# A change to a kernel

A Trainium2 kernel in raw Bass. Each change is traced through the code before it is run; then its result is given, and at the end why.

## The inputs

From the reference program:

~~~python
kernel_name = 'mk_seq_postln_d2_jaxref_r8_5dfd17'
~~~

The reference program's inputs, by name, type and shape:

~~~text
L0_attn_x: float32 [2, 1024, 128]
L0_attn_basis_q: float32 [32, 128]
L0_attn_phase_q: float32 [128, 32]
L0_attn_amp_q: float32 [128, 32]
L0_attn_basis_k: float32 [32, 128]
L0_attn_phase_k: float32 [128, 32]
L0_attn_amp_k: float32 [128, 32]
L0_attn_basis_v: float32 [32, 128]
L0_attn_phase_v: float32 [128, 32]
L0_attn_amp_v: float32 [128, 32]
L0_attn_basis_o: float32 [32, 128]
L0_attn_phase_o: float32 [128, 32]
L0_attn_amp_o: float32 [128, 32]
L0_ffn_router_w: float32 [128, 8]
L0_ffn_w1: float32 [8, 128, 512]
L0_ffn_b1: float32 [8, 512]
L0_ffn_w2: float32 [8, 512, 128]
L0_ffn_b2: float32 [8, 128]
L0_ffn_sw1: float32 [128, 512]
L0_ffn_sb1: float32 [512]
L0_ffn_sw2: float32 [512, 128]
L0_ffn_sb2: float32 [128]
L1_attn_W_in: float32 [128, 512]
L1_attn_conv_w: float32 [256, 1, 4]
L1_attn_conv_b: float32 [256]
L1_attn_W_x: float32 [256, 40]
L1_attn_W_dt: float32 [8, 256]
L1_attn_b_dt: float32 [256]
L1_attn_A_log: float32 [256, 16]
L1_attn_D: float32 [256]
L1_attn_W_out: float32 [256, 128]
L1_ffn_cn_w1: float32 [128, 128]
L1_ffn_cn_b1: float32 [128]
L1_ffn_cn_w2: float32 [128, 64]
L1_ffn_cn_b2: float32 [64]
L1_ffn_cn_w3: float32 [64, 32]
L1_ffn_cn_b3: float32 [32]
L1_ffn_cn_w4: float32 [32, 1]
L1_ffn_cn_b4: float32 [1]
L1_ffn_gc_w1: float32 [128, 64]
L1_ffn_gc_b1: float32 [64]
L1_ffn_gc_w2: float32 [64, 32]
L1_ffn_gc_b2: float32 [32]
L1_ffn_gc_w3: float32 [32, 1]
L1_ffn_gc_b3: float32 [1]
L1_ffn_adaptive_range: float32 [1]
~~~

## The kernel

This version passes the check below. Parts that the changes do not touch are left out, as marked.

~~~python
from contextlib import ExitStack
import concourse.bass as bass
from concourse import mybir
F32 = mybir.dt.float32
BF16 = mybir.dt.bfloat16
I32 = mybir.dt.int32
ALU = mybir.AluOpType
ACT = mybir.ActivationFunctionType
AX = mybir.AxisListType.X
P = 128
B, L, C = 2, 1024, 128
NTOK = B * L
NT = NTOK // P
CH = 512
NCH = NTOK // CH
HEADS, HD, HARM = 16, 8, 32
UNITS = B * HEADS
ROWS = 9 * HD
TOP = 8 * HD
UNIT_LOADED, TWIN_LOADED = 6 * 16, 4 * 16
ALL_UNITS = UNITS // 4 * UNIT_LOADED
KT = L // P
SCALE = HD ** -0.5
EPS = 1e-5
TWO_PI = 6.283185307179586
PI_HI = 6.28125
PI_MID = 0.0019350051879882812
PI_LO = TWO_PI - PI_HI - PI_MID
ROUND = 12582912.0
EXP, FF, CAP = 8, 512, 640
FT, ST = FF // P, CAP // P
SLOTS = EXP * CAP
SHARED_SCALE = 0.1
EXP_FLOOR = -87.3
GATE_EPS = 1.1920929e-07
DIN, ST_N, TAPS, RANK = 256, 16, 4, 8
DT = DIN // P
SCANS = B * DT * ST_N
HRING = 4
LOG_RATE_MAX = 80.0
CYCLES = 3
NET_LOADS = 22
NET_STEPS = 6
ARENA = 33 * 1024
B1_ROW, SB1_ROW, CONVB_ROW, BDT_ROW, D_ROW, CNB1_ROW, BROWS = 0, 32, 36, 38, 40, 42, 43
NPROB = 4
ITEMS, T_AT = 17, 4
MAXT_READ = 16 + T_AT + 1
LAST_READ = 16 + ITEMS + ITEMS * (UNITS - 2) + 1
class Chain:
    def __init__(self, eng, sem):
        self.eng, self.sem, self.n = eng, sem, 0
    def __call__(self, ins):
        self.mark(ins)
        self.wait()
    def mark(self, ins):
        ins.then_inc(self.sem, 1)
        self.n += 1
        return ins
    def wait(self):
        self.eng.wait_ge(self.sem, self.n)
def build(nc, a, out):
    ctx = ExitStack()
    with ctx:
        def sb(name, shape, dt=F32):
            return ctx.enter_context(nc.sbuf_tensor(name, shape, dt))
        def sem(name):
            return ctx.enter_context(nc.semaphore(name))
        def dram(name, shape, dt=F32):
            return nc.dram_tensor(name, shape, dt, kind="Internal").ap()
        pair = [ctx.enter_context(nc.psum_tensor(f"pair{i}", [P, 2 * CH], F32)) for i in range(4)]
        bank = [pair[i // 2][:, (i % 2) * CH:(i % 2 + 1) * CH] for i in range(8)]
# ... lines 73 to 82 left out
        ident = sb("ident", [P, P])
        ident_b = sb("ident_b", [P, P], BF16)
        xnum = sb("xnum", [P, NT, C + 1])
        xres = xnum[:, :, 0:C]
# ... lines 87 to 94 left out
        AR = sb("arena", [P, ARENA])
        used = [0]
        def ar(nfloat):
            at = used[0]
            used[0] += nfloat
            assert used[0] <= ARENA, used[0]
            return AR[:, at:at + nfloat]
# ... lines 102 to 138 left out
        before = sb("before", [P, P], BF16)
# ... lines 140 to 144 left out
        R = {n: sb("r_" + n, [P, EXP, NT]) for n in ("lg", "ls", "ex", "gates", "t1", "t2")}
        RW = {n: sb("rw_" + n, [P, 2, EXP, NT]) for n in ("mask", "incl", "pos", "keep", "t")}
# ... lines 147 to 185 left out
        U_PAIR, GATE_PAIR, DELTA_PAIR, BC_PAIR = (0, 1, 0, 3), (2, 3, 2, 2), (0, 3, 2, 0), (1, 1)
# ... lines 187 to 192 left out
        wout = sb("wout", [P, DT, C])
        sel = sb("sel", [96, 2 * ST_N, P], BF16)
        cw1, cw2, cw3, cw4 = (sb(f"cw{j + 1}", [P, n]) for j, n in enumerate((P, P // 2, P // 4, 1)))
        cb2, cb3, cb4 = sb("cb2", [P, 1]), sb("cb3", [P, 1]), sb("cb4", [P, 1])
        gw = [sb(f"gw{j}", sh) for j, sh in ((1, [P, 64]), (2, [64, 32]), (3, [32, 1]))]
        gb1, gb2, gb3 = sb("gb1", [64, 1]), sb("gb2", [32, 1]), sb("gb3", [P, 1])
        w4b, gw3b = sb("w4b", [P, P]), sb("gw3b", [32, P])
        rng = sb("rng", [P, 1])
        sgn = sb("sgn", [P, 1])
        gmean = sb("gmean", [P, 2, B])
        g1, g2, gf = sb("g1", [64, B]), sb("g2", [32, B]), sb("gf", [P, B])
        c_in = sb("c_in", [P, 4, B])
        ln_stats = sb("ln_stats", [P, NT, 6])
        lnv = sb("lnv", [P, NT, 2])
        def one(tile, g):
            return tile[:, bass.ds(g, 1), :].rearrange("p o n -> p (o n)")
        S = {}
        def s_(name):
            if name not in S:
                S[name] = sem(name)
            return S[name]
        def ln_start(dve, v, ch, t0, n):
            for t in range(t0, t0 + n):
                ch.mark(v.bn_stats(ln_stats[:, t, :], xres[:, t, :]))
            ch.wait()
            for t in range(t0, t0 + n):
                ch.mark(v.bn_aggr(lnv[:, t, :], ln_stats[:, t, :]))
            ch.wait()
            v.tensor_scalar(lnv[:, t0:t0 + n, 1], lnv[:, t0:t0 + n, 1], EPS, None, ALU.add).then_inc(s_("ln_var"), 1)
        def ln_end(dve, v, ch, t0, n, count, ready):
            dve.wait_ge(s_("ln_sqrt"), count)
            ch(v.reciprocal(lnv[:, t0:t0 + n, 1], lnv[:, t0:t0 + n, 1]))
            for t in range(t0, t0 + n):
                last = v.tensor_scalar(xres[:, t, :], xres[:, t, :], lnv[:, t, 0:1], lnv[:, t, 1:2], ALU.subtract, ALU.mult)
                last.then_inc(s_(ready), 1)
        block = ctx.enter_context(nc.Block())
        @block.sync
        def _(sp):
# ... lines 231 to 256 left out
            def column(t):
                return t.rearrange("(p o) -> p o", o=1)
            def everywhere(t):
                return bass.AP(tensor=t.tensor, offset=0, ap=[[0, P], [1, 1]])
            for dst, src in [(cw1[:, :], a[f + "cn_w1"]), (cw2[:, :], a[f + "cn_w2"])] + \
# ... lines 262 to 264 left out
                    [(cb3[32 * j:32 * j + 32, :], column(a[f + "cn_b3"])) for j in range(4)] + \
                    [(gw[j][:, :], a[f + f"gc_w{j + 1}"]) for j in range(3)] + \
                    [(gb1[:, :], column(a[f + "gc_b1"])), (gb2[:, :], column(a[f + "gc_b2"])),
                     (cb4[:, :], everywhere(a[f + "cn_b4"])), (gb3[:, :], everywhere(a[f + "gc_b3"])),
                     (rng[:, :], everywhere(a[f + "adaptive_range"]))]:
                sp.dma_start(dst, src).then_inc(s_("net_loaded"), 16)
# ... lines 271 to 292 left out
            def load_max(count, slot, m):
                sp.wait_ge(s_("ring_read"), count)
                sp.dma_start(qbuf[96:99, slot, :], mT[0:24, m, :]).then_inc(s_(f"max_loaded{slot}"), 16)
            def load_heads(u, n, loaded):
                row, b = (u % HEADS) * HD, u // HEADS
                for par in range(2):
                    src = bass.AP(tensor=head_out_d.tensor, offset=(u * 2 + par) * (HD + 1) * L,
                                  ap=[[2 * (HD + 1) * L, n], [L, HD], [1, L]])
                    sp.dma_start(o_par[row:row + n * HD, par, b * L:(b + 1) * L], src).then_inc(s_(loaded), 16)
            def load_dens(b, loaded):
                for par in range(2):
                    src = bass.AP(tensor=head_out_d.tensor, offset=((b * HEADS * 2 + par) * (HD + 1) + HD) * L,
                                  ap=[[L // 4, 4], [2 * (HD + 1) * L, HEADS], [1, L // 4]])
                    sp.dma_start(den[64 * b:64 * b + 64, par, :], src).then_inc(s_(loaded), 16)
# ... lines 307 to 353 left out
            def load_weights(e, s):
                sp.dma_start(w1r[:, s, :], bass.AP(tensor=a["L0_ffn_w1"].tensor, offset=e * C * FF, ap=[[FF, C], [1, FF]]))\
                    .then_inc(s_(f"expert_loaded{s}"), 16)
                sp.dma_start(w2r[:, s, :, :], bass.AP(tensor=a["L0_ffn_w2"].tensor, offset=e * FF * C,
                                                      ap=[[C, P], [P * C, FT], [1, C]])).then_inc(s_(f"expert_loaded{s}"), 16)
            def load_slots(e, s):
                sp.dma_start(xer[:, s, :, :], bass.AP(tensor=slot_x_d.tensor, offset=e * CAP * (C + 1),
                                                      ap=[[C + 1, P], [P * (C + 1), ST], [1, C + 1]]))\
                    .then_inc(s_(f"slots_loaded{s}"), 16)
# ... lines 363 to 368 left out
            def expert_io(i, s):
                e = 2 * i + s
                sp.wait_ge(s_("xeT_done"), e + 1)
                sp.wait_ge(s_("number_kept"), e + 1)
                load_slots(e + 2, s)
                sp.wait_ge(s_("ye_ready"), e + 2)
                load_weights(e + 2, s)
# ... lines 376 to 395 left out
            def twist(i, h):
                sp.wait_ge(s_("state_ready"), NCH * i + 2 * h + 2)
                for dst, src in ((0, 64), (64, 0)):
                    sp.dma_start(tw_in[dst:dst + 64, 2 * h:2 * h + 2, :].rearrange("p c n -> p (c n)"),
                                 xT[src:src + 64, h * L:(h + 1) * L]).then_inc(s_(f"loaded{h}"), 16)
# ... lines 401 to 409 left out
        def _(pool):
# ... lines 411 to 422 left out
            pool.wait_ge(s_("qk_cleared"), 1)
            ch(g.memset(ident_b[:], 0.0))
            ch(g.affine_select(out=ident_b[:], in_=ident_b[:], compare_op=ALU.not_equal, fill=1.0, base=0,
                               pattern=[[-1, P]], channel_multiplier=1))
            ch.mark(g.memset(neg1[:, :], -1.0))
            ch(g.memset(vst[:, :, :, :], 0.0))
            ch(g.memset(vst[:, :, :, HD:HD + 1], 1.0))
            def stage_v(u, s):
                src = vtok[:, :, :, :, :].rearrange("p b h k d -> p (b h) k d")
                return g.tensor_copy(vst[:, s, :, 0:HD], src[:, bass.ds(u, 1), :, :].rearrange("p o k d -> p (o k) d"))
# ... lines 433 to 454 left out
                def __init__(self, start):
                    self.start, self.n = start, 0
                def __call__(self, ins):
                    ins.then_inc(s_("pool_chain"), 1)
                    self.n += 1
                    pool.wait_ge(s_("pool_chain"), self.start + self.n)
# ... lines 461 to 483 left out
            split_max(0, 0, ch)
            ch(g.memset(sel[:], 0.0))
            split_max(1, 1, ch)
            def clear_sel(q):
                ch(g.affine_select(out=sel[:], in_=sel[:], compare_op=ALU.not_equal, fill=1.0, base=-32 * q,
                                   pattern=[[-1, 2 * ST_N], [0, P]], channel_multiplier=1))
            def make_expand():
# ... lines 491 to 533 left out
            def scatter_y(s, k):
                g.indirect_dma_start(out=picked_d[:, :],
                                     out_offset=bass.IndirectOffsetOnAxis(ap=back_i[:, s, k:k + 1], axis=0),
                                     in_=yer[:, s, k, :], in_offset=None).then_inc(s_(f"ye_stored{s}"), 16)
# ... lines 538 to 569 left out
            def finish_delta(q):
                g.tensor_tensor(delta[:, q, :], delta[:, q, :], sp_l[:, q, :], ALU.add).then_inc(s_("later_terms"), 1)
            def finish_du(q):
                pool.wait_ge(s_("later_terms"), 2 * q - 1)
                g.tensor_tensor(du[:, q, :], delta[:, q, :], uu[:, q, :], ALU.mult).then_inc(s_("later_terms"), 1)
# ... lines 575 to 591 left out
        def _(act):
# ... lines 593 to 625 left out
            def exps(G, kt, w):
                act.wait_ge(s_("st_done"), G + 2)
                act.wait_ge(s_("probs_free"), G + 1)
                sc.activation(probs[:, kt % NPROB, :], st_pair[kt % 2][:, :], ACT.Exp, scale=SCALE)\
                    .then_inc(s_("exp_done"), 1)
# ... lines 631 to 641 left out
                sc.copy(pvs[:, s % 2, :], pv_bank).then_inc(s_("pv_copied"), 1)
                if last and s == 3:
                    act.wait_ge(s_("pv_copied"), UNITS + 1)
                    for qh in range(2):
                        dst = bass.AP(tensor=head_out_d.tensor, offset=(u * 2 + 1) * (HD + 1) * L + qh * CH,
                                      ap=[[L, HD + 1], [1, CH]])
                        act.dma_start(dst, pvs[64 + 32 * qh:64 + 32 * qh + HD + 1, 1, :]).then_inc(s_("head_stored1"), 16)
            with act.Fori(0, UNITS // 4 - 1) as i:
                for s in range(4):
                    unit(i, s, False)
            for s in range(4):
                unit(UNITS // 4 - 1, s, True)
            for b in range(B):
                for gi in (2 * b, 2 * b + 1):
                    act.wait_ge(s_("ln_var"), gi + 1)
                    sc.activation(lnv[:, 4 * gi:4 * gi + 4, 1], lnv[:, 4 * gi:4 * gi + 4, 1], ACT.Sqrt).then_inc(s_("ln_sqrt"), 1)
                for c in (2 * b, 2 * b + 1):
                    act.wait_ge(s_("xT_done"), 1 * NCH + c + 1)
                    sc.copy(xT[:, c * CH:(c + 1) * CH], bank[c][:, :]).then_inc(s_("x_turned"), 1)
            act.wait_ge(s_("biasT_ready"), 1)
            act.wait_ge(s_("logits_shifted"), 1)
            sc.activation(R["ex"][:, :, :], R["ls"][:, :, :], ACT.Exp).then_inc(s_("gate_exp"), 1)
            for c in range(NCH):
                if c >= 2:
                    act.wait_ge(s_("shared_done"), c - 1)
                for f in range(FT):
                    act.wait_ge(s_("shared_up"), c * FT + f + 1)
                    sc.activation(hsT[:, c % 2, f, :], bank[f][:, :], ACT.Silu, bias=biasT[:, SB1_ROW + f:SB1_ROW + f + 1])\
                        .then_inc(s_("shared_act"), 1)
            def expert_act(i, s):
                e = 2 * i + s
                act.wait_ge(s_("ye_done"), e + 1)
                for f in range(FT):
                    act.wait_ge(s_("up_done"), FT * e + f + 1)
                    sc.activation(hT[:, f, :].rearrange("p (h n) -> p h n", h=2),
                                  pair[1 + f % 2][:, :].rearrange("p (h n) -> p h n", h=2)[:, :, 0:CAP // 2],
                                  ACT.Silu, bias=biasT[:, bass.ds(FT * e + f, 1)]).then_inc(s_("up_act"), 1)
            with act.Fori(0, EXP // 2) as i:
                for s in range(2):
                    expert_act(i, s)
            act.wait_ge(s_("mask_ready"), 3)
            for gi in range(1, 4):
                act.wait_ge(s_(f"picked{gi}"), 2 * 16)
                for tt in range(4 * gi, 4 * gi + 4):
                    ins = sc.activation(picked[:, 0, tt, :], picked[:, 0, tt, :], ACT.Identity, scale=rt2[:, 4, 0, tt:tt + 1])
                ins.then_inc(s_("first_scaled"), 1)
            def copy_x2T(c):
                act.wait_ge(s_("xT_done"), 2 * NCH + c + 1)
                sc.copy(xT[:, c * CH:(c + 1) * CH], bank[c][:, :]).then_inc(s_("x_turned"), 1)
            for gi in range(4):
                act.wait_ge(s_("ln_var"), 4 + gi + 1)
                sc.activation(lnv[:, 4 * gi:4 * gi + 4, 1], lnv[:, 4 * gi:4 * gi + 4, 1], ACT.Sqrt).then_inc(s_("ln_sqrt"), 1)
                if gi >= 2:
                    copy_x2T(gi - 2)
            def last_tap(q):
                d = q % DT
                act.wait_ge(s_("u_in_done"), q + 1)
                sc.activation(uu[:, q, :], pair[U_PAIR[q]][:, :], ACT.Identity, bias=biasT[:, CONVB_ROW + d:CONVB_ROW + d + 1],
                              scale=convw[:, d, TAPS - 1:TAPS]).then_inc(s_("last_tap"), 1)
            def silu_gate(q):
                act.wait_ge(s_("gate_done"), q + 1)
                sc.activation(gate[:, q, :], pair[GATE_PAIR[q]][:, :], ACT.Silu).then_inc(s_("gate_ready"), 1)
            def silu_u(q):
                act.wait_ge(s_("taps_done"), q + 1)
                sc.activation(uu[:, q, :], uu[:, q, :], ACT.Silu).then_inc(s_("u_ready"), 1)
            def bc_part1(b):
                act.wait_ge(s_("bc_done"), b + 1)
                sl, src = slice(b * L, (b + 1) * L), pair[BC_PAIR[b]]
                sc.copy(low[96:96 + RANK, sl], src[96:96 + RANK, :]).then_inc(s_("low_ready"), 1)
                sc.copy(b_rows[0:ST_N, sl], src[0:ST_N, :]).then_inc(s_("bc_1"), 1)
                sc.copy(bc_parts[0:96, sl], src[0:96, :]).then_inc(s_("bc_1"), 1)
            def bc_part2(b):
                act.wait_ge(s_("bc_rest"), b + 1)
                sl = slice(b * L, (b + 1) * L)
                sc.copy(bc_p2[0:96, sl], bc_r[0:96, sl]).then_inc(s_("bc_2"), 1)
            def exp_abs(q):
                act.wait_ge(s_("delta_done"), q + 1)
                bias = biasT[:, BDT_ROW + q % 2:BDT_ROW + q % 2 + 1]
                sc.activation(sp_l[:, q, :], pair[DELTA_PAIR[q]][:, :], ACT.Abs, bias=bias).then_inc(s_("sp_abs"), 1)
                act.wait_ge(s_("sp_abs"), q + 1)
                sc.activation(du[:, q, :], sp_l[:, q, :], ACT.Exp, scale=-1.0).then_inc(s_("sp_exp"), 1)
            last_tap(0)
            copy_x2T(2)
            copy_x2T(3)
            silu_gate(0)
            last_tap(1)
            silu_u(0)
            silu_gate(1)
            last_tap(2)
            silu_gate(2)
            silu_u(1)
            last_tap(3)
            silu_u(2)
            bc_part1(0)
            silu_gate(3)
            silu_u(3)
            bc_part2(0)
            act.wait_ge(s_("rate_step"), 1)
            sc.activation(alog[:, :, :], alog[:, :, :], ACT.Exp).then_inc(s_("rate_step"), 1)
            exp_abs(0)
            bc_part1(1)
            exp_abs(1)
            exp_abs(2)
            bc_part2(1)
            exp_abs(3)
            for q in range(B * DT):
                act.wait_ge(s_("sp_exp"), q + 1)
                act.wait_ge(s_("sp_w_ready"), q + 1)
                sc.activation(sp_l[:, q, :], sp_w[:, q, :], ACT.Ln).then_inc(s_("sp_ln"), 1)
            act.wait_ge(s_("rate_step"), 3)
            act.wait_ge(s_("sp_relu"), B * DT)
            for k in range(SCANS):
                q, n = k // ST_N, k % ST_N
                if q == 0 and n == 0:
                    act.wait_ge(s_("first_terms"), 1)
                if q > 0 and n == 0:
                    act.wait_ge(s_("later_terms"), 2 * q - 1)
                if k >= 2:
                    act.wait_ge(s_("h_ready"), k - 1)
                sc.activation(dA_pair[k % 2][:, :], delta[:, q, :], ACT.Exp, scale=alog[:, q % DT, n:n + 1])\
                    .then_inc(s_("dA_ready"), 1)
            def copy_x3T(c):
                act.wait_ge(s_("xT_done"), 3 * NCH + c + 1)
                sc.copy(xT[:, c * CH:(c + 1) * CH], bank[c][:, :]).then_inc(s_("state_ready"), 1)
            for gi in range(4):
                act.wait_ge(s_("ln_var"), 8 + gi + 1)
                sc.activation(lnv[:, 4 * gi:4 * gi + 4, 1], lnv[:, 4 * gi:4 * gi + 4, 1], ACT.Sqrt).then_inc(s_("ln_sqrt"), 1)
                if gi >= 2:
                    copy_x3T(gi - 2)
            copy_x3T(2)
            copy_x3T(3)
            act.wait_ge(s_("net_loaded"), NET_LOADS * 16)
            def global_act(n, dst, src, function, bias, scale=1.0):
                act.wait_ge(s_("global_mm"), n + 1)
                sc.activation(dst, src, function, bias=bias, scale=scale).then_inc(s_("global_act"), 1)
            def gelu1(i, h, k):
                act.wait_ge(s_(f"net_mm{h}"), NET_STEPS * i + k + 1)
                sc.activation(m1[:, 2 * h + k, :], bank[2 * h + k][:, :], ACT.Gelu, bias=biasT[:, CNB1_ROW:CNB1_ROW + 1])\
                    .then_inc(s_(f"net_act{h}"), 1)
            def gelu2(i, h):
                act.wait_ge(s_(f"net_mm{h}"), NET_STEPS * i + 3)
                sc.activation(m2[:, h, :], bank[4 + h][:, :], ACT.Gelu, bias=cb2[:, :]).then_inc(s_(f"net_act{h}"), 1)
            def gelu3(i, h):
                rows = slice(64 * h, 64 * h + 64)
                act.wait_ge(s_(f"net_mm{h}"), NET_STEPS * i + 4)
                sc.activation(m3[rows, :], bank[6][rows, :], ACT.Gelu, bias=cb3[rows, :]).then_inc(s_(f"net_act{h}"), 1)
            def tanh(i, h):
                for k in range(2):
                    act.wait_ge(s_(f"net_mm{h}"), NET_STEPS * i + 4 + k + 1)
                    act.wait_ge(s_("state_ready"), NCH * i + 2 * h + 2)
                    sc.activation(tf[:, 2 * h + k, :], bank[2 * h + k][:, :], ACT.Tanh, bias=cb4[:, :], scale=0.5)\
                        .then_inc(s_(f"net_act{h}"), 1)
            gelu1(0, 0, 0)
            gelu1(0, 0, 1)
            act.wait_ge(s_("mean_ready"), 1)
            global_act(0, g1[:, :], bank[7][0:64, 0:B], ACT.Gelu, gb1[:, :])
            gelu2(0, 0)
            global_act(1, g2[:, :], bank[7][0:32, 0:B], ACT.Gelu, gb2[:, :])
            gelu3(0, 0)
            global_act(2, gf[:, :], bank[7][:, 0:B], ACT.Tanh, gb3[:, :], 0.5)
            for i in range(CYCLES):
                if i > 0:
                    gelu3(i, 0)
                gelu1(i, 1, 0)
                gelu1(i, 1, 1)
                tanh(i, 0)
                gelu2(i, 1)
                if i + 1 < CYCLES:
                    gelu1(i + 1, 0, 0)
                gelu3(i, 1)
                if i + 1 < CYCLES:
                    gelu1(i + 1, 0, 1)
                    gelu2(i + 1, 0)
                tanh(i, 1)
            for gi in range(4):
                act.wait_ge(s_("ln_var"), 12 + gi + 1)
                sc.activation(lnv[:, 4 * gi:4 * gi + 4, 1], lnv[:, 4 * gi:4 * gi + 4, 1], ACT.Sqrt).then_inc(s_("ln_sqrt"), 1)
        @block.vector
        def _(dve):
            v = nc.vector
            ch = Chain(dve, s_("dve_chain"))
            dve.wait_ge(s_("phase_loaded"), 4 * 16)
            ph = wph[:, :, :].rearrange("p j h -> p (j h)")
            ch(v.tensor_scalar(wtmp[:, 1, :], ph, 1.0 / TWO_PI, 0.25, ALU.mult, ALU.add))
            ch(v.tensor_scalar(wtmp[:, 0, :], wtmp[:, 1, :], ROUND, None, ALU.add))
            ch(v.tensor_scalar(wtmp[:, 1, :], wtmp[:, 0, :], ROUND, None, ALU.subtract))
            ch(v.scalar_tensor_tensor(wtmp[:, 0, :], wtmp[:, 1, :], -PI_HI, ph, ALU.mult, ALU.add))
            ch(v.scalar_tensor_tensor(wtmp[:, 2, :], wtmp[:, 1, :], -PI_MID, wtmp[:, 0, :], ALU.mult, ALU.add))
            ch(v.scalar_tensor_tensor(wtmp[:, 0, :], wtmp[:, 1, :], -PI_LO, wtmp[:, 2, :], ALU.mult, ALU.add))
            ch(v.tensor_scalar(wtmp[:, 2, :], wtmp[:, 0, :], TWO_PI / 4, 3.1415925, ALU.add, ALU.min))
            v.tensor_scalar(wtmp[:, 0, :], wtmp[:, 2, :], -3.1415925, None, ALU.max).then_inc(s_("args_ready"), 1)
            for c in range(1, NCH, 2):
                dve.wait_ge(s_("xT_done"), c + 1)
                v.tensor_copy(xT[:, c * CH:(c + 1) * CH], bank[c][:, :]).then_inc(s_("xT_copied_v"), 1)
            dve.wait_ge(s_("sin_done"), 1)
            dve.wait_ge(s_("amp_loaded"), 4 * 16)
            v.tensor_tensor(wtmp[:, 2, :], wtmp[:, 1, :], wam[:, :, :].rearrange("p j h -> p (j h)"), ALU.mult)\
                .then_inc(s_("wcos_ready"), 1)
            dve.wait_ge(s_("wcosT_done"), 1)
            v.tensor_copy(wcosT[:], bank[4][:, 0:P]).then_inc(s_("wcos_ready"), 1)
            dve.wait_ge(s_("weff_done"), 1)
            for j in range(4):
                v.tensor_copy(weff[:, j, :], bank[4 + j][:, 256:256 + C]).then_inc(s_("weff_copied"), 1)
            dve.wait_ge(s_("weff_done"), 2)
            v.tensor_copy(biasT[:, :], bank[5][:, 0:BROWS]).then_inc(s_("biasT_ready"), 1)
            n = 0
            for b in range(B):
                for w, split in ((0, q_split), (1, k_split)):
                    for c in (2 * b, 2 * b + 1):
                        dve.wait_ge(s_("part1_done"), n + 1)
                        if n >= 4:
                            dve.wait_ge(s_("split_done"), n - 3)
                        v.tensor_tensor(resid[:, n % 4, :], bank[4 * w + c][:, :], split[:, 0, c * CH:(c + 1) * CH],
                                        ALU.subtract).then_inc(s_("resid_done"), 1)
                        dve.wait_ge(s_("resid_done"), n + 1)
                        dve.wait_ge(s_("part2_done"), n + 1)
                        v.tensor_tensor(split[:, 2, c * CH:(c + 1) * CH], resid[:, n % 4, :],
                                        split[:, 1, c * CH:(c + 1) * CH], ALU.subtract).then_inc(s_("split_done"), 1)
                        n += 1
            def reduce_pass(v_unit, mslot, item0, maxT_slot):
                item = item0
                for n in range(16):
                    if n == T_AT and maxT_slot is not None:
                        dve.wait_ge(s_("ring_full"), item + 1)
                        v.tensor_copy(mT[0:24, maxT_slot, :], ring_bank[item % 3][0:24, 0:P]).then_inc(s_("ring_read"), 1)
                        item += 1
                    dve.wait_ge(s_("ring_full"), item + 1)
                    v.reduce_max(mx[:, mslot, n // 2, n % 2:n % 2 + 1], ring_bank[item % 3], AX).then_inc(s_("ring_read"), 1)
                    item += 1
                if v_unit >= 2:
                    dve.wait_ge(s_("max_split"), v_unit - 1)
                dve.wait_ge(s_("ring_read"), item)
                v.tensor_tensor(rowmax[:, mslot, :], mx[:, mslot, :, 0], mx[:, mslot, :, 1], ALU.max)\
                    .then_inc(s_("max_ready"), 1)
            reduce_pass(0, 0, 0, None)
            reduce_pass(1, 1, 16, 0)
            def normalise(b, dens, spread_banks):
                rows, sl = slice(64 * b, 64 * b + 64), slice(b * L, (b + 1) * L)
                dve.wait_ge(s_(dens), (4, 2)[b] * 16)
                ch(v.tensor_tensor(den[rows, 0, :], den[rows, 0, :], den[rows, 1, :], ALU.add))
                v.reciprocal(den[rows, 1, :], den[rows, 0, :]).then_inc(s_("recip_ready"), 1)
                dve.wait_ge(s_(f"o_loaded{b}"), 4 * 16)
                ch(v.tensor_tensor(o_par[:, 0, sl], o_par[:, 0, sl], o_par[:, 1, sl], ALU.add))
                for h in range(2):
                    c = 2 * b + h
                    dve.wait_ge(s_("recip_spread"), c + 1)
                    v.tensor_tensor(onorm[:, c * CH:(c + 1) * CH], o_par[:, 0, c * CH:(c + 1) * CH], spread_banks[h],
                                    ALU.mult).then_inc(s_("onorm_ready"), 1)
            def project(b, out_banks):
                for h in range(2):
                    gi = 2 * b + h
                    dve.wait_ge(s_("attn_done"), gi + 1)
                    xg = xres[:, 4 * gi:4 * gi + 4, :]
                    ch(v.tensor_tensor(xg, xg, out_banks[h].rearrange("p (t c) -> p t c", t=4), ALU.add))
                    ln_start(dve, v, ch, 4 * gi, 4)
            def unit(i, s, last):
                u = 4 * i + s
                dve.wait_ge(s_(f"max_loaded{(s - 1) % 4}"), 16 * (i + (1 if s else 0)) + 16)
                if not (last and s >= 2):
                    reduce_pass(u + 2, s % 2, 33 + ITEMS * u, (s + 1) % 2)
                elif s == 2:
                    dve.wait_ge(s_("ring_full"), 33 + ITEMS * u + 1)
                    v.tensor_copy(mT[0:24, 1, :], ring_bank[0][0:24, 0:P]).then_inc(s_("ring_read"), 1)
                    normalise(0, "o_loaded0", bank[1:3])
                else:
                    project(0, bank[0:2])
            for i in range(UNITS // 4):
                for s in range(4):
                    unit(i, s, i == UNITS // 4 - 1)
            for gi in range(2):
                ln_end(dve, v, ch, 4 * gi, 4, gi + 1, "x1_ready")
            normalise(1, "den_loaded1", bank[5:7])
            project(1, (bank[7], bank[5]))
            for gi in range(2, 4):
                ln_end(dve, v, ch, 4 * gi, 4, gi + 1, "x1_ready")
            et = lambda ap: ap.rearrange("p e t -> p t e")
            over_e = lambda ap: ap.unsqueeze(1).to_broadcast([P, EXP, NT])
            lg, ls, ex, gates, t1, t2 = (R[n][:, :, :] for n in ("lg", "ls", "ex", "gates", "t1", "t2"))
            mask, incl, pos, keep, tw = (RW[n][:, :, :, :] for n in ("mask", "incl", "pos", "keep", "t"))
            dve.wait_ge(s_("logits_done"), 1)
            ch(v.tensor_copy(lg, bank[4][:, 0:NT * EXP].rearrange("p (t e) -> p e t", e=EXP)))
            ch(v.reduce_max(rt[:, 0, :], et(lg), AX))
            v.tensor_tensor(ls, lg, over_e(rt[:, 0, :]), ALU.subtract).then_inc(s_("logits_shifted"), 1)
            dve.wait_ge(s_("logits_shifted"), 1)
            ch(v.scalar_tensor_tensor(t1, ls, 0.0, rank[:, :, :], ALU.is_equal, ALU.mult))
            ch(v.reduce_max(rt[:, 1, :], et(t1), AX))
            ch(v.tensor_tensor(mask[:, 0], t1, over_e(rt[:, 1, :]), ALU.is_equal))
            v.tensor_copy(mask_b[:, 0], mask[:, 0]).then_inc(s_("mask_ready"), 1)
            def place(w):
                et2 = lambda ap: ap.rearrange("p (e t) -> p e t", e=EXP)
                flat = lambda ap: ap.rearrange("p e t -> p (e t)")
                earlier, totals = bank[5 + 2 * w][:, 0:EXP * NT], bank[5 + 2 * w][:, EXP * NT:2 * EXP * NT]
                dve.wait_ge(s_("places_done"), w + 1)
                ch(v.tensor_tensor_scan(flat(incl[:, w]), carry[:, :], totals, 0.0, ALU.mult, ALU.add))
                ch(v.tensor_tensor(tw[:, w], incl[:, w], et2(totals), ALU.subtract))
                ch(v.tensor_tensor(pos[:, w], tw[:, w], et2(earlier), ALU.add))
                if w == 0:
                    ch.mark(v.tensor_scalar(cap1[:, :], incl[:, 0, :, NT - 1], float(CAP), None, ALU.min))
                else:
                    ch(v.tensor_tensor(pos[:, 1], pos[:, 1], cap1[:, :].unsqueeze(2).to_broadcast([P, EXP, NT]), ALU.add))
                ch.mark(v.scalar_tensor_tensor(flat(keep[:, w]), flat(pos[:, w]), float(CAP), flat(mask[:, w]), ALU.is_lt, ALU.mult))
                ch(v.tensor_tensor(tw[:, w], pos[:, w], first[:, :, :], ALU.add))
                ch(v.tensor_tensor(tw[:, w], tw[:, w], keep[:, w], ALU.mult))
                ch(v.tensor_reduce(rt2[:, 0, w], et(tw[:, w]), AX, ALU.add))
                v.tensor_tensor(slot_i[:, w], rt2[:, 0, w], spill[:, :], ALU.add).then_inc(s_("slot_ready"), 1)
            place(0)
            ch(v.tensor_scalar(t2, ls, EXP_FLOOR, None, ALU.max))
            ch(v.scalar_tensor_tensor(t1, mask[:, 0], EXP_FLOOR, t2, ALU.mult, ALU.add))
            ch(v.reduce_max(rt[:, 2, :], et(t1), AX))
            ch(v.tensor_tensor(t2, t1, over_e(rt[:, 2, :]), ALU.is_equal))
            ch(v.tensor_tensor(t1, t2, rank[:, :, :], ALU.mult))
            ch(v.reduce_max(rt[:, 3, :], et(t1), AX))
            ch(v.tensor_tensor(mask[:, 1], t1, over_e(rt[:, 3, :]), ALU.is_equal))
            v.tensor_copy(mask_b[:, 1], mask[:, 1]).then_inc(s_("mask_ready"), 1)
            dve.wait_ge(s_("gate_exp"), 1)
# ... lines 957 to 1040 left out
            def bc_rest(b):
                sl = slice(b * L, (b + 1) * L)
                dve.wait_ge(s_("bc_1"), 2 * b + 2)
                v.tensor_tensor(bc_r[0:96, sl], pair[BC_PAIR[b]][0:96, :], bc_parts[0:96, sl], ALU.subtract)\
                    .then_inc(s_("bc_rest"), 1)
            def bc_split(b):
                sl = slice(b * L, (b + 1) * L)
                dve.wait_ge(s_("bc_2"), b + 1)
                dve.wait_ge(s_("bc_rest"), b + 1)
                ch(v.tensor_copy(bc_parts[32:64, sl], bc_p2[32:64, sl]))
                v.tensor_tensor(bc_parts[64:96, sl], bc_r[64:96, sl], bc_p2[64:96, sl], ALU.subtract)\
                    .then_inc(s_("bc_ready"), 1)
# ... lines 1053 to 1080 left out
            def scan(k):
                dve.wait_ge(s_("dA_ready"), k + 1)
                dve.wait_ge(s_("dBu_ready"), k + 1)
                if k >= HRING:
                    dve.wait_ge(s_("y_added"), k - HRING + 1)
                v.tensor_tensor_scan(hh[:, k % HRING, :], dA_pair[k % 2][:, :], dBu[:, k % HRING, :], 0.0, ALU.mult, ALU.add)\
                    .then_inc(s_("h_ready"), 1)
            def weigh(k):
                dve.wait_ge(s_("h_ready"), k + 1)
                dve.wait_ge(s_("c_ready"), k + 1)
                v.tensor_tensor(hh[:, k % HRING, :], hh[:, k % HRING, :], c_pair[:, :], ALU.mult)\
                    .then_inc(s_("hc_ready"), 1)
            def finish_y(q):
                d = q % DT
                dve.wait_ge(s_("y_added"), ST_N * (q + 1))
                v.scalar_tensor_tensor(uu[:, q, :], uu[:, q, :], biasT[:, D_ROW + d:D_ROW + d + 1], y_pair[:, :],
                                       ALU.mult, ALU.add).then_inc(s_("y_read"), 1)
                dve.wait_ge(s_("y_read"), q + 1)
                v.tensor_tensor(gate[:, q, :], gate[:, q, :], uu[:, q, :], ALU.mult).then_inc(s_("y_ready"), 1)
# ... lines 1100 to 1107 left out
            dve.wait_ge(s_("net_loaded"), NET_LOADS * 16)
            ch.mark(v.tensor_copy(gw3b[:, :], gw[2][:, 0:1].to_broadcast([32, P])))
            ch.mark(v.tensor_copy(w4b[:, :], cw4[:, 0:1].to_broadcast([P, P])))
            ch(v.tensor_scalar(cb4[:, :], cb4[:, :], 0.5, None, ALU.mult))
            ch(v.tensor_scalar(gb3[:, :], gb3[:, :], 0.5, None, ALU.mult))
            for gi in range(4):
                dve.wait_ge(s_("mixer_out"), gi + 1)
# ... lines 1115 to 1117 left out
                if gi > 0:
                    ln_end(dve, v, ch, 4 * gi - 4, 4, 8 + gi, "x3_ready")
            ln_end(dve, v, ch, 12, 4, 12, "x3_ready")
            for b in range(B):
                dve.wait_ge(s_("state_ready"), 2 * b + 2)
                ch(v.tensor_reduce(gmean[:, 0, b:b + 1], xT[:, b * L:(b + 1) * L], AX, ALU.add))
            v.tensor_scalar(gmean[:, 1, :], gmean[:, 0, :], 1.0 / L, None, ALU.mult).then_inc(s_("mean_ready"), 1)
            ch(v.tensor_scalar(c_in[:, 3, 0:1], rng[:, :], sgn[:, :], 0.3, ALU.mult, ALU.mult))
            dve.wait_ge(s_("global_act"), 3)
            ch(v.tensor_scalar(c_in[:, 0, :], gf[:, :], 0.7, None, ALU.mult))
            ch(v.tensor_scalar(c_in[:, 1, :], c_in[:, 0, :], rng[:, :], 0.1, ALU.mult, ALU.add))
            ch(v.tensor_scalar(c_in[:, 2, :], c_in[:, 1, :], sgn[:, :], None, ALU.mult))
            def half(tile, h):
                return tile[:, 2 * h:2 * h + 2, :].rearrange("p c n -> p (c n)")
            def steady(i, h):
                dve.wait_ge(s_(f"loaded{h}"), ALL_UNITS + 32 * (i + 1))
                dve.wait_ge(s_("state_ready"), NCH * i + 2 * h + 2)
                ch.mark(v.scalar_tensor_tensor(half(base, h), half(tw_in, h), c_in[:, 2, h:h + 1], xT[:, h * L:(h + 1) * L],
                                               ALU.mult, ALU.add))
            def update(i, h):
                for k in range(2):
                    c = 2 * h + k
                    dve.wait_ge(s_(f"net_act{h}"), NET_STEPS * i + 4 + k + 1)
                    ch(v.scalar_tensor_tensor(prod[:, c, :], tf[:, c, :], c_in[:, 3, 0:1], tw_in[:, c, :], ALU.mult, ALU.mult))
                    v.tensor_tensor(xT[:, c * CH:(c + 1) * CH], base[:, c, :], prod[:, c, :], ALU.add)\
                        .then_inc(s_("state_ready"), 1)
            def add_back(gi):
                dve.wait_ge(s_("back_done"), gi + 1)
                xg = xres[:, 4 * gi:4 * gi + 4, :]
                ch(v.tensor_tensor(xg, xg, bank[gi][:, :].rearrange("p (t c) -> p t c", t=4), ALU.add))
                ln_start(dve, v, ch, 4 * gi, 4)
# ... lines 1149 to 1164 left out
        def _(pe):
# ... lines 1166 to 1202 left out
            def ring_wait(item):
                if item >= 3:
                    pe.wait_ge(s_("ring_read"), item - 2)
            def s_pair(slot, qt, item):
                ring_wait(item + 1)
                t.matmul(ring_bank[item % 3], qbuf[0:TOP, slot, qt * P:(qt + 1) * P], kbuf[0:TOP, slot, 0:CH],
                         start=True, stop=True).then_inc(s_("ring_full"), 1)
                t.matmul(ring_bank[(item + 1) % 3], q2[TOP:P, slot, qt * P:(qt + 1) * P], k2[TOP:P, slot, :],
                         start=True, stop=True).then_inc(s_("ring_full"), 1)
            def max_T(m, mslot, item):
                pe.wait_ge(s_("max_split"), m + 1)
                ring_wait(item)
                t.matmul(ring_bank[item % 3][0:24, 0:P], mparts[:, mslot, :], ident_b[:], start=True, stop=True)\
                    .then_inc(s_("ring_full"), 1)
            def st_half(slot, kt, h):
                return t.matmul(st_pair[kt % 2][:, h * CH:(h + 1) * CH], kbuf[0:99, slot, kt * P:(kt + 1) * P],
                                qbuf[0:99, slot, h * CH:(h + 1) * CH], start=True, stop=True)
# ... lines 1220 to 1245 left out
            def project(c, dst):
                pe.wait_ge(s_("onorm_ready"), c + 1)
                for k in range(4):
                    last = t.matmul(dst[:, k * P:(k + 1) * P], onorm[:, (4 * c + k) * P:(4 * c + k + 1) * P],
                                    weff[:, 3, :], start=True, stop=True)
                last.then_inc(s_("attn_done"), 1)
# ... lines 1252 to 1297 left out
            def x1_T(c):
                pe.wait_ge(s_("x1_ready"), 4 * c + 4)
                for k in range(4):
                    last = t.transpose(bank[c][:, k * P:(k + 1) * P], xres[:, 4 * c + k, :], ident[:])
                last.then_inc(s_("xT_done"), 1)
            def logits(c):
                pe.wait_ge(s_("x_turned"), c + 1)
                for tt in range(4 * c, 4 * c + 4):
                    last = t.matmul(bank[4][:, tt * EXP:(tt + 1) * EXP], xT[:, tt * P:(tt + 1) * P], rw[:, :],
                                    start=True, stop=True)
                return last
# ... lines 1309 to 1321 left out
            def shared_up(c):
                for f in range(FT):
                    if c > 0:
                        pe.wait_ge(s_("shared_act"), (c - 1) * FT + f + 1)
                    t.matmul(bank[f][:, :], sw1[:, f * P:(f + 1) * P], xT[:, c * CH:(c + 1) * CH], start=True, stop=True)\
                        .then_inc(s_("shared_up"), 1)
            def shared_down(c):
                pe.wait_ge(s_("shared_act"), (c + 1) * FT)
                for k in range(4):
                    for f in range(FT):
                        last = t.matmul(bank[4 + c][:, k * C:(k + 1) * C], hsT[:, c % 2, f, k * P:(k + 1) * P], sw2[:, f, :],
                                        start=f == 0, stop=f == FT - 1)
                last.then_inc(s_("shared_down"), 1)
            def places(w):
                pe.wait_ge(s_("mask_ready"), w + 1)
                mb = mask_b[:, w].rearrange("p e t -> p (e t)")
                t.matmul(bank[5 + 2 * w][:, 0:EXP * NT], before[:, :], mb, start=True, stop=True)
                t.matmul(bank[5 + 2 * w][:, EXP * NT:2 * EXP * NT], ones_b[:, :], mb, start=True, stop=True)\
                    .then_inc(s_("places_done"), 1)
            places(0)
            shared_up(0)
            places(1)
            shared_up(1)
            pe.wait_ge(s_("slot_ready"), 2)
            shared_down(0)
            for c in range(1, NCH):
                if c + 1 < NCH:
                    shared_up(c + 1)
                shared_down(c)
            def slots_T(s, count):
                pe.wait_ge(s_(f"slots_loaded{s}"), count)
                for k in range(ST):
                    last = t.transpose(pair[0][:, k * P:(k + 1) * P], xer[:, s, k, 0:C], ident[:])
                last.then_inc(s_("xeT_done"), 1)
            def expert(i, s, last_e):
                e = 2 * i + s
                pe.wait_ge(s_("xeT_ready"), e + 1)
                pe.wait_ge(s_(f"expert_loaded{s}"), 32 * (i + 1))
                for f in range(FT):
                    pe.wait_ge(s_("up_act"), FT * e + f + 2)
                    for h in range(2):
                        last = t.matmul(pair[1 + f % 2][:, h * CH:h * CH + CAP // 2], w1r[:, s, f * P:(f + 1) * P],
                                        xeT[:, s, h * (CAP // 2):(h + 1) * (CAP // 2)], start=True, stop=True)
                    last.then_inc(s_("up_done"), 1)
                if not last_e:
                    slots_T(1 - s, 16 * (i + 1 + s))
                pe.wait_ge(s_("up_act"), FT * (e + 1) + 3)
                pe.wait_ge(s_("ye_ready"), e + 1)
                for k in range(ST):
                    dst = bank[2 + k][:, 0:C] if last_e else pair[3][:, k * C:(k + 1) * C]
                    for f in range(FT):
                        last = t.matmul(dst, hT[:, f, k * P:(k + 1) * P], w2r[:, s, f, :], start=f == 0, stop=f == FT - 1)
                    if last_e or k == ST - 1:
                        last.then_inc(s_("ye_done"), 1)
            pe.wait_ge(s_("shared_act"), NCH * FT)
            pe.wait_ge(s_("shared_done"), NCH)
            pe.sem_inc(s_("up_act"), 3)
            pe.sem_inc(s_("ye_done"), 1)
            slots_T(0, 16)
            with pe.Fori(0, EXP // 2 - 1) as i:
                for s in range(2):
                    expert(i, s, False)
            for s in range(2):
                expert(EXP // 2 - 1, s, s == 1)
            pe.wait_ge(s_("ye_ready"), EXP + ST)
            def x2_T(c):
                pe.wait_ge(s_("x2_ready"), 4 * c + 4)
                for k in range(4):
                    last = t.transpose(bank[c][:, k * P:(k + 1) * P], xres[:, 4 * c + k, :], ident[:])
                last.then_inc(s_("xT_done"), 1)
            x2_T(0)
            x2_T(1)
            pe.wait_ge(s_("mixer_loaded"), 6 * 16)
            pe.wait_ge(s_("x_turned"), NCH + 2)
            def tokens(q, h):
                at = (q // DT) * L + h * CH
                return slice(at, at + CH)
            def u_in(q):
                for h in range(2):
                    last = t.matmul(pair[U_PAIR[q]][:, h * CH:(h + 1) * CH], win[:, (q % DT) * P:(q % DT + 1) * P],
                                    xT[:, tokens(q, h)], start=True, stop=True)
                last.then_inc(s_("u_in_done"), 1)
            def gate_in(q):
                for h in range(2):
                    last = t.matmul(pair[GATE_PAIR[q]][:, h * CH:(h + 1) * CH],
                                    win[:, DIN + (q % DT) * P:DIN + (q % DT + 1) * P], xT[:, tokens(q, h)],
                                    start=True, stop=True)
                last.then_inc(s_("gate_done"), 1)
            def bc(b):
                pe.wait_ge(s_("u_ready"), DT * b + DT)
                for h in range(2):
                    for d in range(DT):
                        last = t.matmul(pair[BC_PAIR[b]][0:104, h * CH:(h + 1) * CH], wx3[:, d, :],
                                        uu[:, DT * b + d, h * CH:(h + 1) * CH], start=d == 0, stop=d == DT - 1)
                last.then_inc(s_("bc_done"), 1)
            def delta_in(q):
                pe.wait_ge(s_("low_ready"), q // DT + 1)
                for h in range(2):
                    last = t.matmul(pair[DELTA_PAIR[q]][:, h * CH:(h + 1) * CH],
                                    wdt[96:96 + RANK, (q % DT) * P:(q % DT + 1) * P], low[96:96 + RANK, tokens(q, h)],
                                    start=True, stop=True)
                last.then_inc(s_("delta_done"), 1)
            u_in(0)
            x2_T(2)
            x2_T(3)
            gate_in(0)
            pe.wait_ge(s_("x_turned"), NCH + 4)
            u_in(1)
            gate_in(1)
            pe.wait_ge(s_("taps_done"), 1)
            u_in(2)
            pe.wait_ge(s_("gate_ready"), 1)
            gate_in(2)
            pe.wait_ge(s_("gate_ready"), 2)
            u_in(3)
            pe.wait_ge(s_("wx3_ready"), 1)
            pe.wait_ge(s_("taps_done"), 2)
            bc(0)
            pe.wait_ge(s_("gate_ready"), 3)
            gate_in(3)
            pe.wait_ge(s_("taps_done"), 3)
            delta_in(0)
            pe.wait_ge(s_("bc_rest"), 1)
            bc(1)
            pe.wait_ge(s_("taps_done"), 4)
            delta_in(1)
            pe.wait_ge(s_("gate_ready"), 4)
            delta_in(2)
            pe.wait_ge(s_("sp_relu"), 1)
            delta_in(3)
            pe.wait_ge(s_("bc_ready"), B)
            pe.wait_ge(s_("sp_relu"), B * DT)
            def spread_c(k):
                at = k // (DT * ST_N) * L
                for h in range(2):
                    ins = t.matmul(c_pair[:, h * CH:(h + 1) * CH], sel[:, ST_N + k % ST_N, :],
                                   bc_parts[0:96, at + h * CH:at + (h + 1) * CH], start=True, stop=True)
                ins.then_inc(s_("c_ready"), 1)
            def add_y(k):
                n = k % ST_N
                if n == 0 and k > 0:
                    pe.wait_ge(s_("y_read"), k // ST_N)
                for h in range(2):
                    ins = t.matmul(y_pair[:, h * CH:(h + 1) * CH], ident[:], hh[:, k % HRING, h * CH:(h + 1) * CH],
                                   start=n == 0, stop=n == ST_N - 1)
                ins.then_inc(s_("y_added"), 1)
            spread_c(0)
            for k in range(SCANS):
                pe.wait_ge(s_("hc_ready"), k + 1)
                if k + 1 < SCANS:
                    spread_c(k + 1)
                add_y(k)
            for c in range(NCH):
                pe.wait_ge(s_("y_ready"), DT * (c // 2) + DT)
                pe.wait_ge(s_("h_ready"), SCANS)
                pe.wait_ge(s_("hc_ready"), SCANS)
                for k in range(4):
                    at = (c % 2) * CH + k * P
                    for d in range(DT):
                        last = t.matmul(bank[c][:, k * P:(k + 1) * P], gate[:, DT * (c // 2) + d, at:at + P], wout[:, d, :],
                                        start=d == 0, stop=d == DT - 1)
                last.then_inc(s_("mixer_out"), 1)
            for c in range(NCH):
                pe.wait_ge(s_("x3_ready"), 4 * c + 4)
                for k in range(4):
                    last = t.transpose(bank[c][:, k * P:(k + 1) * P], xres[:, 4 * c + k, :], ident[:])
                last.then_inc(s_("xT_done"), 1)
            pe.wait_ge(s_("net_loaded"), NET_LOADS * 16)
            def global_layer(n, w, src, dst):
                if n:
                    pe.wait_ge(s_("global_act"), n)
                else:
                    pe.wait_ge(s_("mean_ready"), 1)
                t.matmul(dst, w, src, start=True, stop=True).then_inc(s_("global_mm"), 1)
            def layer1(i, h, k):
                c = 2 * h + k
                pe.wait_ge(s_("state_ready"), NCH * i + c + 1)
                t.matmul(bank[c][:, :], cw1[:, :], xT[:, c * CH:(c + 1) * CH], start=True, stop=True)\
                    .then_inc(s_(f"net_mm{h}"), 1)
            def layer2(i, h):
                for k in range(2):
                    pe.wait_ge(s_(f"net_act{h}"), NET_STEPS * i + k + 1)
                    last = t.matmul(bank[4 + h][64 * k:64 * k + 64, :], cw2[:, :], m1[:, 2 * h + k, :], start=True, stop=True)
                last.then_inc(s_(f"net_mm{h}"), 1)
            def layer3(i, h):
                pe.wait_ge(s_(f"net_act{h}"), NET_STEPS * i + 3)
                for k in range(2):
                    at = 32 * (2 * h + k)
                    last = t.matmul(bank[6][at:at + 32, :], cw3[64 * k:64 * k + 64, :], m2[64 * k:64 * k + 64, h, :],
                                    start=True, stop=True)
                last.then_inc(s_(f"net_mm{h}"), 1)
            def layer4(i, h):
                pe.wait_ge(s_(f"net_act{h}"), NET_STEPS * i + 4)
                for c in (2 * h, 2 * h + 1):
                    t.matmul(bank[c][:, :], w4b[32 * c:32 * c + 32, :], m3[32 * c:32 * c + 32, :], start=True, stop=True)\
                        .then_inc(s_(f"net_mm{h}"), 1)
            def back(c):
                pe.wait_ge(s_("state_ready"), NCH * CYCLES + c + 1)
                for k in range(4):
                    last = t.transpose(bank[c][:, k * P:(k + 1) * P], xT[:, c * CH + k * P:c * CH + (k + 1) * P], ident[:])
                last.then_inc(s_("back_done"), 1)
            layer1(0, 0, 0)
            layer1(0, 0, 1)
            global_layer(0, gw[0][:, :], gmean[:, 1, :], bank[7][0:64, 0:B])
            layer2(0, 0)
            global_layer(1, gw[1][:, :], g1[:, :], bank[7][0:32, 0:B])
            layer3(0, 0)
            global_layer(2, gw3b[:, :], g2[:, :], bank[7][:, 0:B])
            for i in range(CYCLES):
                if i > 0:
                    layer3(i, 0)
                layer1(i, 1, 0)
                layer1(i, 1, 1)
                layer4(i, 0)
                layer2(i, 1)
                if i + 1 < CYCLES:
                    layer1(i + 1, 0, 0)
                layer3(i, 1)
                if i + 1 < CYCLES:
                    layer1(i + 1, 0, 1)
                    layer2(i + 1, 0)
                else:
                    back(0)
                    back(1)
                layer4(i, 1)
            back(2)
            back(3)
_INS = ["L0_attn_x"] + [f"L0_attn_{w}_{j}" for j in "qkvo" for w in ("basis", "phase", "amp")]
_INS += [f"L0_ffn_{n}" for n in ("router_w", "w1", "b1", "w2", "b2", "sw1", "sb1", "sw2", "sb2")]
_INS += [f"L1_attn_{n}" for n in ("W_in", "conv_w", "conv_b", "W_x", "W_dt", "b_dt", "A_log", "D", "W_out")]
_INS += [f"L1_ffn_cn_{w}{j}" for j in (1, 2, 3, 4) for w in "wb"] + [f"L1_ffn_gc_{w}{j}" for j in (1, 2, 3) for w in "wb"]
_INS += ["L1_ffn_adaptive_range"]
_OUTS = [((B, L, C), "float32")]
def kernel(**inputs):
    import numpy as np
    import concourse.bacc as bacc
    from concourse.bass_utils import run_bass_kernel_spmd
    nc = bacc.Bacc("TRN2", target_bir_lowering=False, num_devices=1)
    arrays = {f"in_{n}": np.ascontiguousarray(inputs[n]) for n in _INS}
    a = {n: nc.dram_tensor(f"in_{n}", arrays[f"in_{n}"].shape, mybir.dt.from_np(arrays[f"in_{n}"].dtype),
                           kind="ExternalInput").ap() for n in _INS}
    shape, dtype = _OUTS[0]
    out = nc.dram_tensor("out_0", shape, mybir.dt.from_np(np.dtype(dtype)), kind="ExternalOutput").ap()
    build(nc, a, out)
    r = run_bass_kernel_spmd(nc, [arrays], core_ids=[0])
    return r.results[0]["out_0"]
~~~

## The check

Each version is built for the chip and then run in the instruction-level simulator with its race detector on. The run must end, and the outputs must be finite and agree with the reference within bounds. A version can fail by a data race, a semaphore race, a deadlock, NaN or inf, wrong values, a read of memory that it has not written, or a refusal by the build. The simulator fills memory that was never written with NaN and refuses most reads of bytes that still belong to an earlier tile.

## Change 1, to the kernel above

~~~diff
--- before.py
+++ after.py
@@ -1481,6 +1481,12 @@
                         last = t.matmul(bank[c][:, k * P:(k + 1) * P], gate[:, DT * (c // 2) + d, at:at + P], wout[:, d, :],
                                         start=d == 0, stop=d == DT - 1)
                 last.then_inc(s_("mixer_out"), 1)
+            def warm(n):
+                for _ in range(n):
+                    t.matmul(bank[7][:, CH // 4:CH], ident_b[0:96, :], sel[:, 0:3, :].rearrange("p s n -> p (s n)"),
+                             start=True, stop=True)
+            pe.wait_ge(s_("x3_ready"), 1)
+            warm(8)
             for c in range(NCH):
                 pe.wait_ge(s_("x3_ready"), 4 * c + 4)
                 for k in range(4):
@@ -1522,23 +1528,29 @@
                 last.then_inc(s_("back_done"), 1)
             layer1(0, 0, 0)
             layer1(0, 0, 1)
+            warm(2)
             global_layer(0, gw[0][:, :], gmean[:, 1, :], bank[7][0:64, 0:B])
             layer2(0, 0)
             global_layer(1, gw[1][:, :], g1[:, :], bank[7][0:32, 0:B])
+            warm(2)
             layer3(0, 0)
             global_layer(2, gw3b[:, :], g2[:, :], bank[7][:, 0:B])
             for i in range(CYCLES):
                 if i > 0:
+                    warm(2)
                     layer3(i, 0)
                 layer1(i, 1, 0)
                 layer1(i, 1, 1)
                 layer4(i, 0)
+                warm(2)
                 layer2(i, 1)
+                warm(2)
                 if i + 1 < CYCLES:
                     layer1(i + 1, 0, 0)
                 layer3(i, 1)
                 if i + 1 < CYCLES:
                     layer1(i + 1, 0, 1)
+                    warm(2)
                     layer2(i + 1, 0)
                 else:
                     back(0)
~~~

### Trace

1. The diff, hunk by hunk.
 - Hunk 1 adds `warm(n)`, which issues n matmuls into `bank[7][:, CH // 4:CH]`. Columns are 128 to 511, the stationary operand is `ident_b[0:96, :]`, the moving operand is `sel[:, 0:3, :]`, and there is no increment. PE then waits `x3_ready` >= 1 and calls `warm(8)`.
 - Hunk 2 adds `warm(2)` before `global_layer(0)`, after `global_layer(1)`, before `layer3(i, 0)` for i > 0, on both sides of `layer2(i, 1)`, and before `layer2(i + 1, 0)`.

2. Are the operands legal? `ident_b` is BF16 [128, 128], so the slice gives K = 96, M = 128. `sel` is BF16 [96, 32, 128], and three of its rows flatten to 384 contiguous columns. The output is [128, 384] fp32, 1536 bytes at byte 512 of the bank, ending at 2048. It stays inside one bank, and both operands start at partition 0.

3. Who wrote those bytes? Pool writes `ident_b` by memset and `affine_select`, and `max_T` consumes it after `max_split`. Pool memsets all of `sel`, then selects in it; `make_expand` is partly left out. `spread_c` reads `sel` over all 96 partitions long before, and the printed lines show no later write. The product itself is never read.

4. Could `warm(8)` meet an old reader of bank 7? The scan's PSUM names are partly defined in left-out lines. Printed consumers are the DVE scan, weigh and `finish_y`, and ACT's writes of `dA_pair`. `x3_ready` first rises in `ln_end`, after `mixer_out`, which needs `y_ready`, `h_ready` = SCANS and `hc_ready` = SCANS. All those accesses have finished. The transposes that follow use banks 0 to 3, so this closes.

5. First `warm(2)`: it precedes `global_layer(0)`, and no engine has a bank 7 read pending. Its `start=True` clears bits across the bank, but every global matmul is a single `start=True, stop=True` group in columns 0 to 1. No partial sum is lost.

6. `global_layer(1)` waits `global_act` >= 1, so ACT's first read `bank[7][0:64, 0:B]` is over. It writes `bank[7][0:32, 0:B]` and raises `global_mm` to 2. The next PE instructions are now the two warm matmuls, with no wait.
 ACT runs `global_act(1, g2[:, :], bank[7][0:32, 0:B], ...)` once `global_mm` >= 2. That is exactly while PE is permitted to write bank 7, partitions 0 to 127. Does any line order them? PE next asks about `net_act0` >= 3 in `layer3`, after the warm matmuls; ACT waits for no count raised by them. Nothing orders the pair.

7. Do the different columns save it? Bytes 0 to 7 are read and bytes 512 to 2047 are written. The Trainium skill's PSUM page states that a TensorE write and a ScalarE read in one bank and quadrant collide even at disjoint columns, raise an error, and can return wrong data. Its rule is to guard by bank × quadrant. Quadrant 0 of bank 7 is shared here.

8. Is an overlap in time certain? ACT first runs `gelu2(0, 0)` over 512 columns, which may outlast 768 warm columns. The measured schedule could therefore separate them, but this is timing, not a semaphore. A detector that looks only at overlapping bytes or actual simultaneous cycles could miss the pair.

9. Loop trip i = 0: `global_layer(2)` raises `global_mm` to 3, and ACT reads `bank[7][:, 0:B]` after `gelu3(0, 0)`. PE passes `layer4(0, 0)` at `net_act0` >= 4, the increment of that `gelu3`, which precedes `global_act(2)`. The warm pair after `layer4` thus also has no order against that ACT read, now in all four quadrants.

10. The warm after `layer2(0, 1)` is safe: `layer2` needs `net_act1` >= 1 from `gelu1(0, 1, 0)`, which follows `global_act(2)` in ACT's strict FIFO. Trips i = 1 and i = 2 have no bank 7 reader at all; layers use banks 0 to 6.

11. Counts and progress: `warm` increments nothing, so `net_mm`, `global_mm` and `xT_done` keep their values. The sole new wait, `x3_ready` >= 1, is weaker than the following 4 and is raised by DVE without PE transposes. No deadlock arises.

12. Weighing: values and progress hold, but steps 6 and 9 leave two pairs of PE writes of bank 7 unordered with ACT reads of the same bank and quadrants. The forecast is a PSUM bank conflict, first at `global_act(1)`. The doubt is whether the disjoint columns and likely time gap keep the detector quiet.

Verdict before the run: it fails with a data race (chance of passing: 36 in 100).

### Result

The version failed with a data race.

~~~text
PsumBankConflict: PSUM bank conflict (core 0): Activation READ(pair3) and the earlier PE WRITE(pair3) both use PSUM bank 7, partitions 0-31, and nothing orders them: the earlier instruction is PE instruction #2388 and engine Activation is only synchronized with PE instructions through #2386.
Prior Instruction I-8424 :  PE Matmult out=[dt.float32@pair3_set+640:[[1024, 128], [1, 384]]] in=[dt.bfloat16@sel_set:[[4096, 96], [1, 384]], dt.bfloat16@ident_b_set:[[128, 96], [1, 128]]] start_tensor_calc=True stop_tensor_calc=True tile_size=(128, 128) tile_position=(0, 0) 
Current Instruction I-2432 : ACT Activation wait:S[global_mm]>=2 out=[dt.float32@g2_set:[[2, 32], [1, 2]]] in=[dt.float32@pair3_set+512:[[1024, 32], [1, 2]], dt.float32@gb2_set:[[1, 32], [1, 1]], 1, 0] func=ActivationFunctionType.Gelu  update:S[global_act]++1
~~~

## Trying a fix

Step 6 found it: the PE write I-8424 (PE #2388) is the `warm(2)` after `global_layer(1, ...)`, unordered with ACT's I-2432, which waits `global_mm` >= 2 and is synchronized only through #2386. Step 9's pair is the same slip. Each needs a `global_act` wait before warming.

~~~diff
--- before.py
+++ after.py
@@ -1533,4 +1533,5 @@
             layer2(0, 0)
             global_layer(1, gw[1][:, :], g1[:, :], bank[7][0:32, 0:B])
+            pe.wait_ge(s_("global_act"), 2)
             warm(2)
             layer3(0, 0)
@@ -1543,4 +1544,5 @@
                 layer1(i, 1, 1)
                 layer4(i, 0)
+                pe.wait_ge(s_("global_act"), 3)
                 warm(2)
                 layer2(i, 1)
~~~

`global_act` >= 2 follows ACT's second bank 7 read and >= 3 its last, so both warm pairs become ordered. ACT reaches those reads with `layer2(0, 0)` and `global_layer(1)`, then `layer3(0, 0)` and `global_layer(2)`, already issued, so no cycle forms. The third increment is ordered after the first wait, and later trips find the count already at 3. The remaining risk is a hidden later fault, which the trace of the other warm calls makes unlikely. Chance of passing: 93 in 100.

The patched version passed the check.

The run confirms that the patched version passes; it was not run on a chip. The patch cures the fault and keeps all warm calls. It gives up an overlap: PE now holds the warm pair after `global_layer(1)` and `layer3(0, 0)` until ACT's second bank 7 read ends, and the warm pair after `layer4(0, 0)` until the third ends. No run tested the `global_act` >= 3 line alone, so its need rests on the printed code. No further bank 7 reader is printed in this phase.

## Why change 1 failed

The Trainium skill's PSUM page gives the deciding rule: accesses by two engines are guarded by bank × quadrant, and disjoint columns do not help.

Before the change bank 7 held only the three global results here, and each next `global_layer(n)` waited for `global_act` n.

On a chip an actual overlap raises `PSUM_COLLISION` and can corrupt the read; whether these two overlap in time is not run.

The trace in hindsight. The forecast was right. Step 6 decided it, and step 7 supplied the bank × quadrant rule.

The result settles step 8's doubt: the checker judges missing order and does not need shared bytes. Step 9's second pair, the warm after `layer4(0, 0)` against `global_act(2)`, is unordered by the printed code, though the message does not name it; the patched version orders it with the wait for `global_act` >= 3. Steps 3 and 4 rest partly on left-out lines, and the outcome does not depend on them.

To carry over. When filler matmuls are added to a PSUM bank, check every other engine's access to that bank and quadrant for a wait that orders it with each new write, whichever columns the two use.
